# A change to a kernel

A Trainium2 kernel in raw Bass for eight cores. Each change is traced through the code before it is run; then its result is given, and at the end why.

## The inputs

From the reference program:

~~~python
kernel_name = 'mk_recurrent_d1_jaxref_1024_a8fac0'
~~~

The reference program's inputs, by name, type and shape, before any split over the cores:

~~~text
L0_attn_hidden_states: float32 [16, 2048, 1024]
L0_attn_x0_mu: float32 [1024]
L0_attn_x0_w: float32 [160, 1024]
L0_attn_x2_w: float32 [1024, 160]
L0_attn_x_bias: float32 [5, 1024]
L0_attn_r_w: float32 [512, 1024]
L0_attn_w_w1: float32 [64, 1024]
L0_attn_w_w2: float32 [512, 64]
L0_attn_w_b2: float32 [512]
L0_attn_k_w: float32 [512, 1024]
L0_attn_v_w: float32 [1024, 1024]
L0_attn_g_w: float32 [1024, 1024]
L0_attn_bonus: float32 [4, 128]
L0_attn_gn_w: float32 [1024]
L0_attn_gn_b: float32 [1024]
L0_attn_o_w: float32 [1024, 1024]
L0_ffn_w_gate: int32 [3072, 1024]
L0_ffn_w_up: int32 [3072, 1024]
L0_ffn_w_down: int32 [1024, 3072]
~~~

## The kernel

This version passes the check below. Parts that the changes do not touch are left out, as marked.

~~~python
import numpy as np
import concourse.bass as bass
import concourse.mybir as mybir
from concourse.bass_utils import run_bass_kernel_spmd
F32 = mybir.dt.float32
BF16 = mybir.dt.bfloat16
I32 = mybir.dt.int32
U8 = mybir.dt.uint8
AF = mybir.ActivationFunctionType
ALU = mybir.AluOpType
AX = mybir.AxisListType
B, L, D = 16, 2048, 1024
NCORES = 8
SPC = B // NCORES
T = 512
NMT = L // T
NST = T // 128
NC = D // 128
KD, VD, NH, DK, DV, CH = 512, 1024, 4, 128, 256, 32
GLR, LR, HHID = 64, 32, 3072
NHC = HHID // 128
EPS = 1e-5
INV127 = 1.0 / 127.0
NCH = T // CH
W33 = NCH * 33
def host_consts():
    t = np.arange(128)
    sel = np.tile((t[:, None] < t[None, :]).astype(np.uint8), (1, NH))
    sm = np.ones((128, NCH, 33), np.float32)
    sm[:, :, 0] = 0.0
    return {"c_ident": np.eye(128, dtype=np.float32), "c_sel": sel,
            "c_smask": sm.reshape(128, W33)}
IR, IW, IK, IV, IG = 0, 1, 2, 3, 4
X0_ORDER = [IW, IR, IK, IV, IG, IW, IW, IW]
def host_weights(inp):
    d = {}
    def lhsT_tiles(w):
        o, i = w.shape
        return np.ascontiguousarray(w.T.reshape(i // 128, 128, o).transpose(1, 0, 2))
    def halves(w):
        return np.stack([lhsT_tiles(w[0:512]), lhsT_tiles(w[512:1024])])
# ... lines 42 to 69 left out
    wd = np.asarray(inp["L0_ffn_w_down"])
    gu = np.stack([wg.reshape(NHC, 128, NC, 128).transpose(0, 3, 2, 1),
                   wu.reshape(NHC, 128, NC, 128).transpose(0, 3, 2, 1)], axis=2)
    d["w_gu"] = np.ascontiguousarray(gu)
    d["w_fd"] = np.ascontiguousarray(
        wd.T.reshape(NHC, 128, 2, 512).transpose(2, 1, 0, 3))
    return d
WSHAPES = {
# ... lines 78 to 83 left out
    "w_gnw": ([128, D], F32), "w_gnb": ([128, D], F32),
    "w_x0mu": ([128, NC], F32),
    "w_gu": ([NHC, 128, 2, NC, 128], I32), "w_fd": ([2, 128, NHC, 512], I32),
    "c_ident": ([128, 128], F32), "c_sel": ([128, NH * 128], U8),
    "c_smask": ([128, W33], F32),
}
N_MT = SPC * NMT
LAST = N_MT - 1
NGU = 4
RING = ["r", "k", "v0", "v1", "g0", "g1", "o0", "o1"]
LAST_CAST_GU = [3 if h < NGU else 2 + (h + h // 4) % 4 for h in range(NHC)]
LAST_CAST_RING = [3, 3, 3, 3, 4, 4, 1, 1]
LAST_CAST_WD = [[0, 0, 0, 0], [0, 0, 0, 0]]
LAST_CAST = 5
MIX_POS = {IW: 0, IR: 1, IK: 2, IV: 3, IG: 4}
XIN_SLOT = {IW: 0, IR: 1, IK: 0, IV: 1, IG: 0}
def tally(uses):
    casts = plain = kept = 0
    for i, last in uses:
        if i <= last:
            casts += 1
            kept += i == last
        else:
            plain += 1
    return casts, plain, kept
def gu_counts(it, hc):
    return tally([(i, LAST_CAST_GU[h]) for i in range(it + 1)
                  for h in range(hc % NGU, NHC, NGU) if (i, h) <= (it, hc)])
def ring_counts(it, j):
    return tally([(i, LAST_CAST_RING[h]) for i in range(it + 1)
                  for h in range(j % 4, 8, 4) if (i, h) <= (it, j)])
def wd_counts(it, half, g):
    return tally([(i, LAST_CAST_WD[h][g]) for i in range(it + 1)
                  for h in range(2) if (i, h) <= (it, half)])
def build_program():
    nc = bass.Bass("TRN2", target_bir_lowering=False)
    x_d = nc.dram_tensor("x", [SPC, L, D], F32, kind="ExternalInput").ap()
    out_d = nc.dram_tensor("out", [SPC, L, D], F32, kind="ExternalOutput").ap()
    wdr = {n: nc.dram_tensor(n, shp, dt, kind="ExternalInput").ap()
           for n, (shp, dt) in WSHAPES.items()}
    kept_gu = nc.dram_tensor("kept_gu", [NHC, 128, 2, NC, 128], BF16).ap()
    kept_ring = nc.dram_tensor("kept_ring", [8, 128, NC, 512], BF16).ap()
    kept_wd = nc.dram_tensor("kept_wd", [2, 4, 128, 6, 512], BF16).ap()
    ring_src = [wdr["w_r"], wdr["w_k"], wdr["w_v"][0], wdr["w_v"][1],
                wdr["w_g"][0], wdr["w_g"][1], wdr["w_o"][0], wdr["w_o"][1]]
    A = nc.alloc_sbuf_tensor
    sb_ring = A("sb_ring", [128, 4, NC, 512], BF16)
    sb_wx0 = A("sb_wx0", [128, NC, 256], BF16)
    sb_ww1 = A("sb_ww1", [128, NC, GLR], BF16)
# ... lines 133 to 141 left out
    sb_smask = A("sb_smask", [128, W33], BF16)
    sb_wd = A("sb_wd", [128, NHC, 512], BF16)
    sb_gu = A("sb_gu", [128, NGU, 2, NC, 128], BF16)
    sb_hall = A("sb_hall", [128, NHC, T], BF16)
    sb_xnT = A("sb_xnT", [128, NC, T], BF16)
    sb_dT = A("sb_dT", [128, NC, T], BF16)
# ... lines 148 to 204 left out
    PB = [nc.alloc_psum_tensor("PB%d" % i, [128, 512], F32) for i in range(8)]
    GB = [PB[0], PB[2]]
    UB = [PB[1], PB[3]]
    PM = PB[4:8]
# ... lines 209 to 214 left out
    sems = {}
    def S(name):
        if name not in sems:
            sems[name] = nc.alloc_semaphore(name)
        return sems[name]
    (d_id, d_cst, d_x0w, d_x2w, d_w2c, d_gn) = (
        S("d_" + n) for n in ("id", "cst", "x0w", "x2w", "w2c", "gn"))
    d_x = [S("d_x0"), S("d_x1")]
    d_res = [S("d_res%d" % t) for t in range(NST)]
    d_out = [S("d_out%d" % t) for t in range(NST)]
    d_gu = [S("d_gu%d" % i) for i in range(NGU)]
    d_ring = [S("d_ring%d" % i) for i in range(4)]
    d_wd = [S("d_wd%d" % i) for i in range(4)]
    l_gu = [S("l_gu%d" % i) for i in range(NGU)]
    l_ring = [S("l_ring%d" % i) for i in range(4)]
    l_wd = [S("l_wd%d" % i) for i in range(4)]
    k_gu = [S("k_gu%d" % i) for i in range(NGU)]
    k_ring = [S("k_ring%d" % i) for i in range(4)]
    k_wd = [S("k_wd%d" % i) for i in range(4)]
    (a_stat, a_x5, a_silu, a_h1, a_q, a_k, a_we, a_exE, a_exI, a_exS, a_dd,
     a_v, a_g, a_D, a_ksT, a_ogT) = (S("a_" + n) for n in (
         "stat", "x5", "silu", "h1", "q", "k", "we", "exE", "exI", "exS", "dd",
         "v", "g", "D", "ksT", "ogT"))
    (v_init, v_xnt, v_xnT, v_xin0, v_mx, v_xin, v_h, v_qk, v_dg, v_scan, v_suf,
     v_fac, v_S, v_o, v_sel, v_bn, v_og, v_sg, v_out) = (
         S("v_" + n) for n in (
             "init", "xnt", "xnT", "xin0", "mx", "xin", "h", "qk", "dg", "scan",
             "suf", "fac", "S", "o", "sel", "bn", "og", "sg", "out"))
    (t_xn, t_gu, t_x0, t_mx, t_w1, t_r, t_k, t_w2, t_dg, t_v, t_g, t_mt, t_ks,
     t_ow, t_wd, t_D, t_og, t_O) = (S("t_" + n) for n in (
         "xn", "gu", "x0", "mx", "w1", "r", "k", "w2", "dg", "v", "g", "mt",
         "ks", "ow", "wd", "D", "og", "O"))
# ... lines 247 to 254 left out
        def _(e):
            for s_ in all_sems[0::5]:
                e.sem_clear(s_)
        @pre.gpsimd
        def _(e):
            for s_ in all_sems[1::5]:
                e.sem_clear(s_)
        @pre.scalar
        def _(e):
            for s_ in all_sems[2::5]:
                e.sem_clear(s_)
        @pre.vector
        def _(e):
            for s_ in all_sems[3::5]:
                e.sem_clear(s_)
        @pre.tensor
        def _(e):
            for s_ in all_sems[4::5]:
                e.sem_clear(s_)
    def tok(it, t):
        s, m = divmod(it, NMT)
        return s, slice(m * T + t * 128, m * T + (t + 1) * 128)
    def out_banks(it, t):
        return PB[2:4] if it == LAST and t == 2 else P_o
    def d_unit(u):
        return (u % 4, u // 4)
    def sync_program(e):
        def load_x(it, j):
            n = 4 * it + j
            s, ts = tok(it, j)
            if it == 0:
                e.dma_start(x_first[j], x_d[s, ts, :]).then_inc(
                    d_x[j] if j < 2 else d_xp[j - 2], 16)
                return
            if j < 2:
                e.wait_ge(t_v, 8 * it)
            else:
                e.wait_ge(v_xnt, n - 1)
            e.dma_start(x_ln[j % 2], x_d[s, ts, :]).then_inc(d_x[j % 2], 16)
        def load_res(it, t):
            s, ts = tok(it, t)
            if t < 2:
                e.wait_ge(t_g, 8 * (it + 1))
            else:
                e.wait_ge(t_D, 8 * it + 5)
            e.dma_start(res[t], x_d[s, ts, :]).then_inc(d_res[t], 16)
        def store_out(it, t):
            s, ts = tok(it, t)
            e.wait_ge(v_out, 4 * it + t + 1)
            if it == LAST and t == 3:
                e.dma_start(out_d[s, ts, 0:512], res[t][:, 0:512]
                            ).then_inc(d_out[t], 16)
                e.wait_ge(v_out, 4 * it + t + 2)
                e.dma_start(out_d[s, ts, 512:1024], res[t][:, 512:1024]
                            ).then_inc(d_out[t], 16)
                return
            e.dma_start(out_d[s, ts, :], res[t]).then_inc(d_out[t], 16)
        def replicate_x5(it, n):
            if n == IG:
                e.wait_ge(t_mx, 10 * it + 2 * MIX_POS[IR] + 2)
            else:
                e.wait_ge(a_x5, it + 1)
            for j in range(4):
                e.dma_start(x5_rep[n][32 * j:32 * j + 32, :], x5_src[n]
                            ).then_inc(d_rep[n], 16)
        def keep_gu(it, hc):
            if it != LAST_CAST_GU[hc]:
                return
            e.wait_ge(d_gu[hc % NGU], 16 * gu_counts(it, hc)[0])
            e.dma_start(kept_gu[hc], sb_gu[:, hc % NGU]
                        ).then_inc(k_gu[hc % NGU], 16)
        def keep_ring(it, j):
            if it != LAST_CAST_RING[j]:
                return
            e.wait_ge(d_ring[j % 4], 32 * ring_counts(it, j)[0])
            e.dma_start(kept_ring[j], sb_ring[:, j % 4]
                        ).then_inc(k_ring[j % 4], 16)
        def keep_wd(it, half, g):
            if it != LAST_CAST_WD[half][g]:
                return
            e.wait_ge(d_wd[g], 32 * wd_counts(it, half, g)[0])
            e.dma_start(kept_wd[half, g], sb_wd[:, 6 * g:6 * g + 6, :]
                        ).then_inc(k_wd[g], 16)
        for j in range(NST):
            load_x(0, j)
        e.dma_start(sb_x0mu[:], wdr["w_x0mu"]).then_inc(d_cst, 16)
        e.dma_start(sb_xb[:], wdr["w_xb"]).then_inc(d_cst, 16)
        e.dma_start(sb_sel[:], wdr["c_sel"]).then_inc(d_cst, 16)
        for it in range(N_MT):
            nxt = it + 1 < N_MT
            keep_gu(it, 4)
            keep_gu(it, 5)
            replicate_x5(it, IR)
            replicate_x5(it, IK)
            replicate_x5(it, IV)
# ... lines 350 to 360 left out
            for hc in range(17, 22):
                keep_gu(it, hc)
            if nxt:
                load_x(it + 1, 0)
                load_x(it + 1, 1)
            keep_ring(it, 5)
            keep_gu(it, 22)
            keep_gu(it, 23)
            load_res(it, 0)
            load_res(it, 1)
            if nxt:
                load_x(it + 1, 2)
            for g in range(4):
                keep_wd(it, 0, g)
            if nxt:
                load_x(it + 1, 3)
            keep_ring(it, 6)
            keep_ring(it, 7)
            if nxt:
                for hc in range(4):
                    keep_gu(it + 1, hc)
            load_res(it, 2)
            load_res(it, 3)
            store_out(it, 0)
            for g in range(4):
                keep_wd(it, 1, g)
            store_out(it, 1)
            if nxt:
                keep_ring(it + 1, 0)
                keep_ring(it + 1, 1)
            store_out(it, 2)
            store_out(it, 3)
        for t in range(NST):
            e.wait_ge(d_out[t], 16 * (N_MT + t // 3))
    def pool_program(e):
        def cast_gu(it, hc):
            if it > LAST_CAST_GU[hc]:
                return
            n = it * NHC + hc
            sl = hc % NGU
            if n >= NGU:
                e.wait_ge(t_gu, n - NGU + 1)
                kept = gu_counts(*divmod(n - NGU, NHC))[2]
                if kept:
                    e.wait_ge(k_gu[sl], 16 * kept)
            e.dma_start(sb_gu[:, sl], wdr["w_gu"][hc],
                        max_dma_last_dim=8192).then_inc(d_gu[sl], 16)
        def cast_ring(it, j, p):
            if it > LAST_CAST_RING[j]:
                return
            sl = j % 4
            if p:
                e.dma_start(sb_ring[:, sl, 4:8], ring_src[j][:, 4:8],
                            max_dma_last_dim=8192).then_inc(d_ring[sl], 16)
                return
            if j < 2 and it:
                e.wait_ge(t_g, 8 * it - 4 + 4 * j)
            elif j < 4 and it:
                e.wait_ge(t_O, 4 * it)
            elif j == 4:
                e.wait_ge(t_r, it + 1)
            elif j == 5:
                e.wait_ge(t_k, it + 1)
            elif j >= 6:
                e.wait_ge(t_v, 8 * it + 4 * (j - 5))
            kept = ring_counts(it, j)[2] - (it == LAST_CAST_RING[j])
            if kept:
                e.wait_ge(k_ring[sl], 16 * kept)
            e.dma_start(sb_ring[:, sl, 0:4], ring_src[j][:, 0:4],
                        max_dma_last_dim=8192).then_inc(d_ring[sl], 16)
        def cast_wd(it, half, g, p):
            if it > LAST_CAST_WD[half][g]:
                return
            c0 = 6 * g + 3 * p
            if p:
                e.dma_start(sb_wd[:, c0:c0 + 3, :],
                            wdr["w_fd"][half, :, c0:c0 + 3, :],
                            max_dma_last_dim=8192).then_inc(d_wd[g], 16)
                return
            k = 2 * it + half
            if k:
                if g < 3:
                    e.wait_ge(t_wd, 3 * (k - 1) + g + 1)
                else:
                    e.wait_ge(t_D, 4 * k)
            kept = wd_counts(it, half, g)[2] - (it == LAST_CAST_WD[half][g])
            if kept:
                e.wait_ge(k_wd[g], 16 * kept)
            e.dma_start(sb_wd[:, c0:c0 + 3, :],
                        wdr["w_fd"][half, :, c0:c0 + 3, :],
                        max_dma_last_dim=8192).then_inc(d_wd[g], 16)
        def ln_rstd(it, j):
            n = 4 * it + j
            st = sb_ls[:, j, :]
            lr = sb_lr[:, j, :]
            if it == 0 and j % 2 == 0:
                e.wait_ge(v_lbn, j // 2 + 1)
                e.tensor_scalar(out=lr[:, 3:4], in0=lr[:, 1:2], scalar1=EPS,
                                scalar2=None, op0=ALU.add).then_inc(p_var, 1)
                e.wait_ge(p_var, n + 1)
                e.tensor_tensor(out=lr[:, 4:5], in0=lr[:, 3:4],
                                in1=sb_mh[:, 0:1], op=ALU.pow).then_inc(p_ln, 1)
                return
            stats = n - 1 if it else j // 2 + 1
            e.wait_ge(a_stat, stats)
            if it:
                e.wait_ge(v_xnt, n - 3)
            e.tensor_scalar(out=lr[:, 0:1], in0=st[:, 0:1], scalar1=1.0 / D,
                            scalar2=None, op0=ALU.mult)
            e.tensor_scalar(out=lr[:, 1:2], in0=st[:, 1:2], scalar1=1.0 / D,
                            scalar2=EPS, op0=ALU.mult, op1=ALU.add
                            ).then_inc(p_mean, 1)
            e.wait_ge(p_mean, stats)
            e.tensor_tensor(out=lr[:, 2:3], in0=lr[:, 0:1], in1=lr[:, 0:1],
                            op=ALU.mult).then_inc(p_msq, 1)
            e.wait_ge(p_msq, stats)
            e.tensor_tensor(out=lr[:, 3:4], in0=lr[:, 1:2], in1=lr[:, 2:3],
                            op=ALU.subtract).then_inc(p_var, 1)
            e.wait_ge(p_var, n + 1)
            e.tensor_tensor(out=lr[:, 4:5], in0=lr[:, 3:4], in1=sb_mh[:, 0:1],
                            op=ALU.pow).then_inc(p_ln, 1)
        def gn_rstd(it, t):
            n = 4 * it + t
            e.wait_ge(v_bn, n + 1)
            if n:
                e.wait_ge(v_og, n)
            e.tensor_scalar(out=sb_ve[:], in0=sb_mv[:, :, 1], scalar1=EPS,
                            scalar2=None, op0=ALU.add).then_inc(p_ve, 1)
            e.wait_ge(p_ve, n + 1)
            e.tensor_tensor(out=sb_rs[:], in0=sb_ve[:], in1=sb_mh[:],
                            op=ALU.pow).then_inc(p_gn, 1)
        e.memset(sb_mh[:], -0.5).then_inc(p_init, 1)
        e.dma_start(sb_id[:], wdr["c_ident"]).then_inc(d_id, 16)
        ln_rstd(0, 0)
        cast_gu(0, 0)
        cast_gu(0, 1)
        ln_rstd(0, 1)
        e.dma_start(sb_wx0[:], wdr["w_x0"]).then_inc(d_x0w, 16)
        ln_rstd(0, 2)
        e.dma_start(sb_wx2[:], wdr["w_x2"]).then_inc(d_x2w, 16)
        cast_gu(0, 2)
        ln_rstd(0, 3)
        e.dma_start(sb_ww1[:], wdr["w_w1"]).then_inc(d_x2w, 16)
        cast_gu(0, 3)
        cast_ring(0, 0, 0)
        cast_ring(0, 0, 1)
        cast_gu(0, 4)
        cast_gu(0, 5)
        e.dma_start(sb_ww2[:], wdr["w_w2"]).then_inc(d_w2c, 16)
        e.dma_start(sb_u[:], wdr["w_u"]).then_inc(d_w2c, 16)
        e.dma_start(sb_smask[:], wdr["c_smask"]).then_inc(d_w2c, 16)
        cast_gu(0, 6)
        cast_gu(0, 7)
# ... lines 514 to 523 left out
        cast_gu(0, 14)
        cast_ring(0, 3, 0)
        cast_gu(0, 15)
        cast_ring(0, 3, 1)
        cast_gu(0, 16)
        cast_ring(0, 4, 0)
        cast_gu(0, 17)
        cast_gu(0, 18)
        cast_ring(0, 4, 1)
        e.dma_start(sb_gnw[:], wdr["w_gnw"]).then_inc(d_gn, 16)
        e.dma_start(sb_gnb[:], wdr["w_gnb"]).then_inc(d_gn, 16)
        cast_gu(0, 19)
        cast_wd(0, 0, 0, 0)
        cast_gu(0, 20)
        cast_ring(0, 5, 0)
        cast_gu(0, 21)
        cast_gu(0, 22)
        cast_ring(0, 5, 1)
        cast_gu(0, 23)
        cast_wd(0, 0, 0, 1)
        for g in range(1, 4):
            cast_wd(0, 0, g, 0)
            cast_wd(0, 0, g, 1)
        for it in range(N_MT):
            nxt = it + 1 < N_MT
            if it:
                for hc in range(4, 8):
                    cast_gu(it, hc)
                for j in range(2, 6):
                    for p in range(2):
                        cast_ring(it, j, p)
                        cast_gu(it, 4 * j + 2 * p)
                        cast_gu(it, 4 * j + 2 * p + 1)
            else:
                for j in (6, 7):
                    cast_ring(0, j, 0)
                    cast_ring(0, j, 1)
            if it == 1:
                for j in (6, 7):
                    cast_ring(1, j, 0)
                    cast_ring(1, j, 1)
            if nxt:
                ln_rstd(it + 1, 0)
                if it:
                    for hc in range(4):
                        cast_gu(it + 1, hc)
            for t in range(NST):
                if nxt and t < 3:
                    ln_rstd(it + 1, t + 1)
                gn_rstd(it, t)
                if t == 1:
                    for g in range(4):
                        cast_wd(it, 1, g, 0)
                        cast_wd(it, 1, g, 1)
                if t == 2 and it == 0:
                    for hc in range(4):
                        cast_gu(1, hc)
                if t == 2 and nxt:
                    for j in (0, 1):
                        cast_ring(it + 1, j, 0)
                        cast_ring(it + 1, j, 1)
    def scalar_program(e):
        def load_gu(it, hc):
            if it >= N_MT or it <= LAST_CAST_GU[hc]:
                return
            sl = hc % NGU
            kept = gu_counts(it, hc)[2]
            if it <= LAST_CAST + 1:
                e.wait_ge(k_gu[sl], 16 * kept)
            e.dma_start(sb_gu[:, sl], kept_gu[hc]).then_inc(l_gu[sl], 16)
        def load_ring(it, j):
            if it >= N_MT or it <= LAST_CAST_RING[j]:
                return
            sl = j % 4
            kept = ring_counts(it, j)[2]
            if it <= LAST_CAST + 1:
                e.wait_ge(k_ring[sl], 16 * kept)
            e.dma_start(sb_ring[:, sl], kept_ring[j]).then_inc(l_ring[sl], 16)
        def load_wd(it, half, g):
            if it >= N_MT or it <= LAST_CAST_WD[half][g]:
                return
            k = 2 * it + half
            if g < 3:
                e.wait_ge(t_wd, 3 * (k - 1) + g + 1)
            if it <= LAST_CAST + 1:
                e.wait_ge(k_wd[g], 16 * wd_counts(it, half, g)[2])
            e.dma_start(sb_wd[:, 6 * g:6 * g + 6, :], kept_wd[half, g]
                        ).then_inc(l_wd[g], 16)
        def ln_stat(it, j):
            n = 4 * it + j
            if it:
                src = x_ln[j % 2]
                e.wait_ge(d_x[j % 2], 16 * (n // 2))
                e.wait_ge(p_ln, n - 3)
                e.wait_ge(v_h, NHC * it)
            else:
                src = x_first[j]
                e.wait_ge(d_x[1] if j == 1 else d_xp[1], 16)
            e.drain()
            e.activation(out=junk, in_=src, func=AF.Copy,
                         bias=0.0, scale=1.0, accum_out=sb_ls[:, j, 0:1])
            e.drain()
            e.activation(out=junk, in_=src, func=AF.Square,
                         accum_out=sb_ls[:, j, 1:2]).then_inc(a_stat, 1)
        def silu_gu(it, hc):
            p = hc % 2
            n = it * NHC + hc
            e.wait_ge(t_gu, n + 1)
            if n >= 2:
                e.wait_ge(v_h, n - 1)
            e.activation(out=sb_scr[:, p, :], in_=GB[p][:], func=AF.Silu,
                         bias=0.0, scale=INV127).then_inc(a_silu, 1)
            load_gu(*divmod(n + NGU, NHC))
        def silu_down(it, u):
            t, half = d_unit(u)
            e.wait_ge(t_D, 8 * it + u + 1)
            if u == 0 and it:
                e.wait_ge(v_sg, 4 * it)
            e.activation(out=gff[:, t * D + half * 512:t * D + half * 512 + 512],
                         in_=PB[u % 2][:], func=AF.Silu, bias=0.0, scale=INV127
                         ).then_inc(a_D, 1)
        def copy_ksT(it, t):
            e.wait_ge(t_ks, 4 * it + t + 1)
            e.activation(out=sb_ksT[:].rearrange("p h t -> p (h t)"),
                         in_=P_tr[:, 0:512], func=AF.Copy, bias=0.0, scale=1.0
                         ).then_inc(a_ksT, 1)
        def copy_ogT(it, t):
            n = 4 * it + t
            e.wait_ge(t_og, n + 1)
            if n:
                e.wait_ge(t_O, n)
            e.activation(out=sb_ogT[:].rearrange("p c t -> p (c t)"), in_=P_og,
                         func=AF.Copy, bias=0.0, scale=1.0).then_inc(a_ogT, 1)
# ... lines 657 to 697 left out
        silu_gu(0, 1)
        for it in range(N_MT):
            nxt = it + 1 < N_MT
            e.wait_ge(t_x0, it + 1)
            e.activation(out=sb_x5[:, 0, :], in_=PM[2][:], func=AF.Tanh)
# ... lines 703 to 736 left out
            for half in range(2):
                for t in range(NST):
                    e.wait_ge(t_v, 8 * it + 4 * half + t + 1)
                    if half == 0 and t == 0 and it:
                        e.wait_ge(v_o, 4 * it)
                    e.activation(out=sb_v[:, t, half * 512:half * 512 + 512],
# ... lines 743 to 748 left out
            for hc in range(19, 24):
                silu_gu(it, hc)
                if hc in (20, 22):
                    load_ring(it, hc // 2 - 4)
            if nxt:
                ln_stat(it + 1, 0)
            for half in range(2):
                if half == 1:
                    copy_ksT(it, 0)
                for t in range(NST):
                    e.wait_ge(t_g, 8 * it + 4 * half + t + 1)
                    e.activation(out=sb_gate[:, t, half * 512:half * 512 + 512],
                                 in_=PM[t][:], func=AF.Silu).then_inc(a_g, 1)
                load_ring(it + 1, half)
            for t in range(NST):
                if nxt and t < 3:
                    ln_stat(it + 1, t + 1)
                if t >= 2:
# ... lines 767 to 784 left out
    def vector_program(e):
        def make_h(it, hc):
            p = hc % 2
            n = it * NHC + hc
            e.wait_ge(a_silu, n + 1)
            if hc == 0 and it:
                e.wait_ge(t_D, 8 * it)
            e.scalar_tensor_tensor(out=sb_hall[:, hc, :], in0=UB[p][:],
                                   scalar=INV127, in1=sb_scr[:, p, :],
                                   op0=ALU.mult, op1=ALU.mult).then_inc(v_h, 1)
        def ln_xnt(it, j):
            n = 4 * it + j
            e.wait_ge(p_ln, n + 1)
            if n >= 2:
                e.wait_ge(t_xn, n - 1)
            e.tensor_scalar(out=xnt[j % 2],
                            in0=x_ln[j % 2] if it else x_first[j],
                            scalar1=sb_lr[:, j, 0:1], op0=ALU.subtract,
                            scalar2=sb_lr[:, j, 4:5], op1=ALU.mult
                            ).then_inc(v_xnt, 1)
        def copy_xnT(it, j):
            n = 4 * it + j
            e.wait_ge(t_xn, n + 1)
            if j == 0 and it:
                e.wait_ge(t_gu, NHC * it)
            e.tensor_copy(out=sb_xnT[:, :, j * 128:(j + 1) * 128],
                          in_=P_tr.rearrange("p (c t) -> p c t", c=NC)
                          ).then_inc(v_xnT, 1)
# ... lines 813 to 835 left out
        def mix_half(it, n, half):
# ... lines 837 to 839 left out
            if half == 0:
                if n == IW:
                    if it:
                        e.wait_ge(t_g, 8 * it)
                        e.wait_ge(d_out[0], 16 * it)
                        e.wait_ge(d_out[1], 16 * it)
# ... lines 846 to 859 left out
        def mix_sum(it, n):
            p = XIN_SLOT[n]
            e.drain()
            e.tensor_tensor(out=sb_xin[:, p], in0=sb_xin[:, p], in1=sb_xnT[:],
                            op=ALU.add).then_inc(v_xin, 1)
        def bcast(g):
            return g.unsqueeze(2).broadcast_to([128, NH * NCH, CH])
        def chunks(x):
            return x[:].rearrange("p h (c j) -> p (h c) j", j=CH)
        def flat(x):
            return x[:].rearrange("p h t -> p (h t)")
        def qk_product(it):
            e.wait_ge(a_q, 4 * it + 4)
            e.wait_ge(a_k, 4 * it + 4)
            if it:
                e.wait_ge(t_mt, 4 * it)
            e.tensor_tensor(out=flat(sb_x64), in0=flat(sb_q), in1=flat(sb_k),
                            op=ALU.mult).then_inc(v_qk, 1)
        def clear_pads(it):
            e.memset(sb_wc[:, :, :, 0:1], 0.0)
        def copy_diag(it):
            e.wait_ge(t_dg, it + 1)
            e.tensor_copy(out=sb_diag[:], in_=PM[3][:, 0:16]).then_inc(v_dg, 1)
# ... lines 883 to 928 left out
            def half_blocks(x, half):
                return x[:].rearrange("p h (b f j) -> p (h b) f j", f=2, j=64
                                      )[:, :, half, :].rearrange(
                                          "p b (c j) -> p b c j", j=CH)
# ... lines 933 to 945 left out
        def select_scores(it, t):
            e.wait_ge(t_mt, 4 * it + t + 1)
            if it == 0 and t == 0:
                e.wait_ge(d_cst, 48)
            e.copy_predicated(out=sb_mt[:].rearrange("p h t -> p (h t)"),
                              mask=sb_sel[:], data=P_mt[:]).then_inc(v_sel, 1)
        def update_state(it, t):
            e.wait_ge(t_ow, 4 * it + t + 1)
            for h in range(NH):
                e.scalar_tensor_tensor(
                    out=sb_S[:, h, :], in0=sb_S[:, h, :],
                    scalar=sb_GS[:, 4 * h + t:4 * h + t + 1],
                    in1=P_w[h // 2][:, 256 * (h % 2):256 * (h % 2) + 256],
                    op0=ALU.mult, op1=ALU.add)
            e.drain()
            e.tensor_copy(out=sb_Sb[:].rearrange("p h v -> p (h v)"),
                          in_=sb_S[:].rearrange("p h v -> p (h v)")
                          ).then_inc(v_S, 1)
        def evac_o(it, t):
            for h in range(NH):
                i = e.scalar_tensor_tensor(
                    out=o_sb[:, 256 * h:256 * h + 256],
                    in0=sb_v[:, t, 256 * h:256 * h + 256],
                    scalar=sb_diag[:, 4 * t + h:4 * t + h + 1],
                    in1=P_o[h // 2][:, 256 * (h % 2):256 * (h % 2) + 256],
                    op0=ALU.mult, op1=ALU.add)
            i.then_inc(v_o, 1)
# ... lines 973 to 1038 left out
        def first_stat(j):
            e.wait_ge(d_x[j] if j < 2 else d_xp[j - 2], 16)
            e.bn_stats(out=sb_bs[:, 2 * (j % 2), :], in_=x_first[j][:, 0:512])
            e.bn_stats(out=sb_bs[:, 2 * (j % 2) + 1, :],
                       in_=x_first[j][:, 512:1024])
            e.drain()
            e.bn_aggr(out=sb_lr[:, j, 0:2],
                      in_=sb_bs[:, 2 * (j % 2):2 * (j % 2) + 2, :].rearrange(
                          "p a b -> p (a b)")).then_inc(v_lbn, 1)
# ... lines 1048 to 1054 left out
        make_h(0, 1)
        for it in range(N_MT):
            nxt = it + 1 < N_MT
            mix_half(it, IW, 0)
            make_h(it, 2)
# ... lines 1060 to 1096 left out
            make_h(it, 23)
            if nxt:
                ln_xnt(it + 1, 0)
            select_scores(it, 0)
            for t in range(NST):
                update_state(it, t)
                evac_o(it, t)
                if nxt:
                    copy_xnT(it + 1, t)
                if t < 3:
                    select_scores(it, t + 1)
                group_norm(it, t)
                if nxt and t < 3:
                    ln_xnt(it + 1, t + 1)
                if t >= 2:
                    output(it, t - 2)
            if nxt:
                shift_and_xin0(it + 1)
                make_h(it + 1, 0)
            output(it, 2)
            if nxt:
                make_h(it + 1, 1)
            output(it, 3)
    def tensor_program(e):
        def xn_transpose(it, j):
# ... lines 1122 to 1125 left out
            if it:
                e.wait_ge(a_ksT, 4 * (it - 1) + j + 1)
            elif j >= 2:
                e.wait_ge(v_xnT, n - 1)
            dst = P_tr if it else P_first[j % 2]
            for c in range(NC):
                i = e.transpose(dst[:, c * 128:(c + 1) * 128],
                                xnt[j % 2][:, c * 128:(c + 1) * 128], sb_id[:])
            i.then_inc(t_xn, 1)
        def gate_up(it, hc):
            p = hc % 2
            n = it * NHC + hc
            sl = n % NGU
            casts, plain, _ = gu_counts(it, hc)
            if it <= LAST_CAST_GU[hc]:
                e.wait_ge(d_gu[sl], 16 * casts)
            else:
                e.wait_ge(l_gu[sl], 16 * plain)
            if hc < 2:
                e.wait_ge(v_xnT, 4 * (it + 1))
                if it:
                    e.wait_ge(a_D, 8 * it - 1)
                    e.wait_ge(v_sel, 4 * it)
            else:
                e.wait_ge(v_h, n - 1)
            for c in range(NC):
                e.matmul(GB[p][:], sb_gu[:, sl, 0, c, :], sb_xnT[:, c, :],
                         start=(c == 0), stop=(c == NC - 1))
            if hc == 0 and it:
                e.wait_ge(a_D, 8 * it)
            for c in range(NC):
                i = e.matmul(UB[p][:], sb_gu[:, sl, 1, c, :], sb_xnT[:, c, :],
                             start=(c == 0), stop=(c == NC - 1))
            i.then_inc(t_gu, 1)
        def wait_ring(it, j):
            casts, plain, _ = ring_counts(it, j)
            if it <= LAST_CAST_RING[j]:
                e.wait_ge(d_ring[j % 4], 32 * casts)
            else:
                e.wait_ge(l_ring[j % 4], 16 * plain)
        def wait_wd(it, half, g):
            casts, plain, _ = wd_counts(it, half, g)
            if it <= LAST_CAST_WD[half][g]:
                e.wait_ge(d_wd[g], 32 * casts)
            else:
                e.wait_ge(l_wd[g], 16 * plain)
        def mix_round(it, n, half):
            if half:
                e.wait_ge(v_mx, 40 * it + 8 * MIX_POS[n] + 4)
            elif n != IW:
                e.wait_ge(d_rep[n], 64 * (it + 1))
            for j in range(4):
                if n == IW:
                    x5 = sb_x5[32 * j:32 * j + 32, min(j, 1), :]
                else:
                    x5 = x5_rep[n][32 * j:32 * j + 32, :]
                i = e.matmul(PM[j][:], sb_wx2[32 * j:32 * j + 32, n, half, :],
                             x5, start=True, stop=True,
                             tile_position=(32 * j, 0))
            i.then_inc(t_mx, 1)
        def wait_xin(it, n):
            e.wait_ge(v_xin, 5 * it + MIX_POS[n] + 1)
        def scores(it, t):
            if t == 0:
                e.wait_ge(v_fac, it + 1)
                e.wait_ge(v_h, NHC * (it + 1))
            else:
                e.wait_ge(v_sel, 4 * it + t)
            b = 128 * t
            for h in range(NH):
                o0 = 128 * h
                for c in range(4):
                    q0 = b + 32 * c
                    e.matmul(P_mt[32 * c:32 * c + 32, o0 + 32 * c:o0 + 32 * c + 32],
                             sb_ke[:, h, q0:q0 + 32], sb_q[:, h, q0:q0 + 32],
                             start=True, stop=True, tile_position=(0, 32 * c),
                             skip_group_check=True)
                for c in (0, 2):
                    q0 = b + 32 * c
                    e.matmul(P_mt[32 * c:32 * c + 32,
                                  o0 + 32 * c + 32:o0 + 32 * c + 64],
                             sb_k[:, h, q0:q0 + 32], sb_q[:, h, q0 + 32:q0 + 64],
                             start=True, stop=True, tile_position=(0, 32 * c),
                             skip_group_check=True)
                i = e.matmul(P_mt[0:64, o0 + 64:o0 + 128],
                             sb_x64[:, h, b:b + 64], sb_x64[:, h, b + 64:b + 128],
                             start=True, stop=True, tile_position=(0, 0),
                             skip_group_check=True)
            i.then_inc(t_mt, 1)
        def ks_transpose(it, t):
            if t == 0:
                e.wait_ge(v_h, NHC * (it + 1))
            elif it + 1 < N_MT:
                e.wait_ge(v_xnT, 4 * (it + 1) + t)
            else:
                e.wait_ge(a_ksT, 4 * it + t)
            for h in range(NH):
                i = e.transpose(P_tr[:, h * 128:(h + 1) * 128],
                                sb_ks[:, h, 128 * t:128 * t + 128], sb_id[:])
            i.then_inc(t_ks, 1)
        def out_and_kv(it, t):
# ... lines 1227 to 1233 left out
            for h in range(NH):
                po = P_o[h // 2][:, 256 * (h % 2):256 * (h % 2) + 256]
                vv = sb_v[:, t, h * 256:(h + 1) * 256]
                if t == 0:
                    e.wait_ge(a_g, 8 * it + 5 + h // 2)
                e.matmul(po, sb_mt[:, h, :], vv, start=True, stop=False,
                         skip_group_check=True)
                e.matmul(po, sb_qt[:, h, 128 * t:128 * t + 128], sb_Sb[:, h, :],
                         start=False, stop=True, skip_group_check=True)
            for h in range(NH):
                pw = P_w[h // 2][:, 256 * (h % 2):256 * (h % 2) + 256]
                if t == 0:
                    e.wait_ge(a_g, 8 * it + 7 + h // 2)
                i = e.matmul(pw, sb_ksT[:, h, :],
                             sb_v[:, t, h * 256:(h + 1) * 256],
                             start=True, stop=True, skip_group_check=True)
            i.then_inc(t_ow, 1)
        def down_first(it, u):
            t, half = d_unit(u)
            if u >= 2:
                e.wait_ge(a_D, 8 * it + u - 1)
            for hc in range(12):
                if hc % 6 == 0 and t == 0:
                    wait_wd(it, half, hc // 6)
                i = e.matmul(PB[u % 2][:], sb_hall[:, hc, 128 * t:128 * t + 128],
                             sb_wd[:, hc, :], start=(hc == 0), stop=False,
                             skip_group_check=True)
                if t == 3 and hc % 6 == 5:
                    i.then_inc(t_wd, 1)
        def down_second(it, u):
            t, half = d_unit(u)
            for hc in range(12, NHC):
                if hc % 6 == 0 and t == 0:
                    wait_wd(it, half, hc // 6)
                i = e.matmul(PB[u % 2][:], sb_hall[:, hc, 128 * t:128 * t + 128],
                             sb_wd[:, hc, :], start=False, stop=(hc == NHC - 1),
                             skip_group_check=True)
                if t == 3 and hc == 17:
                    i.then_inc(t_wd, 1)
            i.then_inc(t_D, 1)
        def og_transpose(it, t):
            s = min(t + 2, 3)
            e.wait_ge(v_og, 4 * it + t + 1)
            e.wait_ge(v_S, 4 * it + s + 1)
            if t == 3 or (it == LAST and t == 2):
                e.wait_ge(a_ogT, 4 * it + t)
            for c in range(NC):
                i = e.transpose(P_og[:, c * 128:(c + 1) * 128],
                                sb_gate[:, t, c * 128:(c + 1) * 128], sb_id[:])
            i.then_inc(t_og, 1)
        def out_proj(it, t):
            po = out_banks(it, t)
            e.wait_ge(a_ogT, 4 * it + t + 1)
            e.wait_ge(v_o, 4 * it + min(t + 2, 3) + 1)
            if it == LAST and t == 2:
                e.wait_ge(a_ksT, 4 * it + 4)
                e.wait_ge(v_sel, 4 * it + 4)
            elif it == LAST and t == 3:
                e.wait_ge(v_sg, 4 * it + 2)
            elif t >= 2:
                e.wait_ge(v_sg, 4 * it + t)
            for half in range(2):
                wait_ring(it, 6 + half)
                for c in range(NC):
                    i = e.matmul(po[half][:], sb_ogT[:, c, :],
                                 sb_ring[:, 2 + half, c, :], start=(c == 0),
                                 stop=(c == NC - 1), skip_group_check=True)
                if it == LAST and t == 3 and half == 0:
                    i.then_inc(t_O, 1)
            i.then_inc(t_O, 1)
# ... lines 1304 to 1307 left out
        for it in range(N_MT):
            nxt = it + 1 < N_MT
            e.wait_ge(v_xin0, it + 1)
            if it == 0:
                e.wait_ge(d_x0w, 16)
            else:
                e.wait_ge(a_ogT, 4 * it)
            for c in range(NC):
# ... lines 1316 to 1324 left out
            if it == 0:
                e.wait_ge(d_x2w, 32)
            else:
                e.wait_ge(v_sg, 4 * it)
            mix_round(it, IW, 0)
# ... lines 1330 to 1347 left out
            for kt in range(4):
                for c in range(NC):
                    i = e.matmul(PM[kt][:],
                                 sb_ring[:, 0, c, kt * 128:(kt + 1) * 128],
                                 sb_xin[:, 1, c, :], start=(c == 0),
                                 stop=(c == NC - 1))
# ... lines 1354 to 1363 left out
            for kt in range(4):
                for c in range(NC):
                    i = e.matmul(PM[kt][:],
                                 sb_ring[:, 1, c, kt * 128:(kt + 1) * 128],
                                 sb_xin[:, 0, c, :], start=(c == 0),
                                 stop=(c == NC - 1))
# ... lines 1370 to 1396 left out
            for half in range(2):
                wait_ring(it, 2 + half)
                for t in range(NST):
                    if half == 0:
                        e.wait_ge(a_we, 4 * it + t + 1)
                    else:
                        e.wait_ge(a_v, 8 * it + t + 1)
                    for c in range(NC):
                        i = e.matmul(PM[t][:],
                                     sb_xin[:, 1, c, 128 * t:128 * t + 128],
                                     sb_ring[:, 2 + half, c, :], start=(c == 0),
                                     stop=(c == NC - 1))
                    i.then_inc(t_v, 1)
# ... lines 1410 to 1418 left out
            for half in range(2):
# ... lines 1420 to 1423 left out
                for t in range(NST):
                    if half == 1:
                        e.wait_ge(a_g, 8 * it + t + 1)
                    for c in range(NC):
                        i = e.matmul(PM[t][:],
                                     sb_xin[:, 0, c, 128 * t:128 * t + 128],
                                     sb_ring[:, half, c, :], start=(c == 0),
                                     stop=(c == NC - 1))
                    i.then_inc(t_g, 1)
            for t in range(NST):
                out_and_kv(it, t)
                if nxt:
                    xn_transpose(it + 1, t)
                if t < 3:
                    scores(it, t + 1)
                if it == 0 and t == 2:
                    og_transpose(0, 0)
                    ks_transpose(0, 3)
                    out_proj(0, 0)
                    down_first(0, 4)
                    down_second(0, 4)
                    down_first(0, 5)
                    down_second(0, 5)
                    continue
                down_first(it, 2 * t)
                if t >= 2:
                    og_transpose(it, t - 2)
                down_second(it, 2 * t)
                if t < 3:
                    ks_transpose(it, t + 1)
                if t >= 2:
                    out_proj(it, t - 2)
                if t == 3 and not nxt:
                    og_transpose(it, 2)
                down_first(it, 2 * t + 1)
                if t == 3 and not nxt:
                    out_proj(it, 2)
                    og_transpose(it, 3)
                down_second(it, 2 * t + 1)
            if nxt:
                og_transpose(it, 2)
                gate_up(it + 1, 0)
# ... lines 1466 to 1476 left out
def kernel(**inputs):
# ... lines 1478 to 1482 left out
    for nm, (shp, dt) in WSHAPES.items():
        src = wts[nm] if nm in wts else cons[nm]
        base[nm] = np.ascontiguousarray(src)
    in_maps = []
# ... lines 1487 to 1494 left out
~~~

## The check

Each version is built for the chip and then run in the instruction-level simulator with its race detector on. The run must end, and the outputs must be finite and agree with the reference within bounds. A version can fail by a data race, a semaphore race, a deadlock, NaN or inf, wrong values, a read of memory that it has not written, or a refusal by the build. The simulator fills memory that was never written with NaN and refuses most reads of bytes that still belong to an earlier tile.

## Change 1, to the kernel above

~~~diff
--- before.py
+++ after.py
@@ -93,7 +93,6 @@
 RING = ["r", "k", "v0", "v1", "g0", "g1", "o0", "o1"]
 LAST_CAST_GU = [3 if h < NGU else 2 + (h + h // 4) % 4 for h in range(NHC)]
 LAST_CAST_RING = [3, 3, 3, 3, 4, 4, 1, 1]
-LAST_CAST_WD = [[0, 0, 0, 0], [0, 0, 0, 0]]
 LAST_CAST = 5
 MIX_POS = {IW: 0, IR: 1, IK: 2, IV: 3, IG: 4}
 XIN_SLOT = {IW: 0, IR: 1, IK: 0, IV: 1, IG: 0}
@@ -112,9 +111,6 @@
 def ring_counts(it, j):
     return tally([(i, LAST_CAST_RING[h]) for i in range(it + 1)
                   for h in range(j % 4, 8, 4) if (i, h) <= (it, j)])
-def wd_counts(it, half, g):
-    return tally([(i, LAST_CAST_WD[h][g]) for i in range(it + 1)
-                  for h in range(2) if (i, h) <= (it, half)])
 def build_program():
     nc = bass.Bass("TRN2", target_bir_lowering=False)
     x_d = nc.dram_tensor("x", [SPC, L, D], F32, kind="ExternalInput").ap()
@@ -224,13 +220,13 @@
     d_out = [S("d_out%d" % t) for t in range(NST)]
     d_gu = [S("d_gu%d" % i) for i in range(NGU)]
     d_ring = [S("d_ring%d" % i) for i in range(4)]
-    d_wd = [S("d_wd%d" % i) for i in range(4)]
+    d_wd = [[S("d_wd%d%d" % (h, i)) for i in range(4)] for h in range(2)]
     l_gu = [S("l_gu%d" % i) for i in range(NGU)]
     l_ring = [S("l_ring%d" % i) for i in range(4)]
     l_wd = [S("l_wd%d" % i) for i in range(4)]
     k_gu = [S("k_gu%d" % i) for i in range(NGU)]
     k_ring = [S("k_ring%d" % i) for i in range(4)]
-    k_wd = [S("k_wd%d" % i) for i in range(4)]
+    k_wd = [[S("k_wd%d%d" % (h, i)) for i in range(4)] for h in range(2)]
     (a_stat, a_x5, a_silu, a_h1, a_q, a_k, a_we, a_exE, a_exI, a_exS, a_dd,
      a_v, a_g, a_D, a_ksT, a_ogT) = (S("a_" + n) for n in (
          "stat", "x5", "silu", "h1", "q", "k", "we", "exE", "exI", "exS", "dd",
@@ -278,6 +274,12 @@
         return PB[2:4] if it == LAST and t == 2 else P_o
     def d_unit(u):
         return (u % 4, u // 4)
+    def wd_place(it, half, g):
+        if it or not half:
+            return sb_wd[:, 6 * g:6 * g + 6, :]
+        if g < 2:
+            return sb_ring[:, g, 0:6, :]
+        return sb_wd[:, 6 * g - 12:6 * g - 6, :]
     def sync_program(e):
         def load_x(it, j):
             n = 4 * it + j
@@ -330,11 +332,11 @@
             e.dma_start(kept_ring[j], sb_ring[:, j % 4]
                         ).then_inc(k_ring[j % 4], 16)
         def keep_wd(it, half, g):
-            if it != LAST_CAST_WD[half][g]:
+            if it:
                 return
-            e.wait_ge(d_wd[g], 32 * wd_counts(it, half, g)[0])
-            e.dma_start(kept_wd[half, g], sb_wd[:, 6 * g:6 * g + 6, :]
-                        ).then_inc(k_wd[g], 16)
+            e.wait_ge(d_wd[half][g], 32)
+            e.dma_start(kept_wd[half, g], wd_place(it, half, g)
+                        ).then_inc(k_wd[half][g], 16)
         for j in range(NST):
             load_x(0, j)
         e.dma_start(sb_x0mu[:], wdr["w_x0mu"]).then_inc(d_cst, 16)
@@ -374,6 +376,8 @@
                 keep_wd(it, 0, g)
             if nxt:
                 load_x(it + 1, 3)
+            keep_wd(it, 1, 0)
+            keep_wd(it, 1, 1)
             keep_ring(it, 6)
             keep_ring(it, 7)
             if nxt:
@@ -382,8 +386,8 @@
             load_res(it, 2)
             load_res(it, 3)
             store_out(it, 0)
-            for g in range(4):
-                keep_wd(it, 1, g)
+            keep_wd(it, 1, 2)
+            keep_wd(it, 1, 3)
             store_out(it, 1)
             if nxt:
                 keep_ring(it + 1, 0)
@@ -413,7 +417,10 @@
                 e.dma_start(sb_ring[:, sl, 4:8], ring_src[j][:, 4:8],
                             max_dma_last_dim=8192).then_inc(d_ring[sl], 16)
                 return
-            if j < 2 and it:
+            if j < 2 and it == 1:
+                e.wait_ge(t_wd, 4 + j)
+                e.wait_ge(k_wd[1][j], 16)
+            elif j < 2 and it:
                 e.wait_ge(t_g, 8 * it - 4 + 4 * j)
             elif j < 4 and it:
                 e.wait_ge(t_O, 4 * it)
@@ -428,27 +435,17 @@
                 e.wait_ge(k_ring[sl], 16 * kept)
             e.dma_start(sb_ring[:, sl, 0:4], ring_src[j][:, 0:4],
                         max_dma_last_dim=8192).then_inc(d_ring[sl], 16)
-        def cast_wd(it, half, g, p):
-            if it > LAST_CAST_WD[half][g]:
-                return
-            c0 = 6 * g + 3 * p
-            if p:
-                e.dma_start(sb_wd[:, c0:c0 + 3, :],
-                            wdr["w_fd"][half, :, c0:c0 + 3, :],
-                            max_dma_last_dim=8192).then_inc(d_wd[g], 16)
-                return
-            k = 2 * it + half
-            if k:
-                if g < 3:
-                    e.wait_ge(t_wd, 3 * (k - 1) + g + 1)
+        def cast_wd(half, g, p):
+            dst = wd_place(0, half, g)
+            if half and not p:
+                if g < 2:
+                    e.wait_ge(t_g, 4 + 4 * g)
                 else:
-                    e.wait_ge(t_D, 4 * k)
-            kept = wd_counts(it, half, g)[2] - (it == LAST_CAST_WD[half][g])
-            if kept:
-                e.wait_ge(k_wd[g], 16 * kept)
-            e.dma_start(sb_wd[:, c0:c0 + 3, :],
-                        wdr["w_fd"][half, :, c0:c0 + 3, :],
-                        max_dma_last_dim=8192).then_inc(d_wd[g], 16)
+                    e.wait_ge(t_wd, g - 1)
+                    e.wait_ge(k_wd[0][g - 2], 16)
+            e.dma_start(dst[:, 3 * p:3 * p + 3, :],
+                        wdr["w_fd"][half, :, 6 * g + 3 * p:6 * g + 3 * p + 3, :],
+                        max_dma_last_dim=8192).then_inc(d_wd[half][g], 16)
         def ln_rstd(it, j):
             n = 4 * it + j
             st = sb_ls[:, j, :]
@@ -533,17 +530,17 @@
         e.dma_start(sb_gnw[:], wdr["w_gnw"]).then_inc(d_gn, 16)
         e.dma_start(sb_gnb[:], wdr["w_gnb"]).then_inc(d_gn, 16)
         cast_gu(0, 19)
-        cast_wd(0, 0, 0, 0)
+        cast_wd(0, 0, 0)
         cast_gu(0, 20)
         cast_ring(0, 5, 0)
         cast_gu(0, 21)
         cast_gu(0, 22)
         cast_ring(0, 5, 1)
         cast_gu(0, 23)
-        cast_wd(0, 0, 0, 1)
+        cast_wd(0, 0, 1)
         for g in range(1, 4):
-            cast_wd(0, 0, g, 0)
-            cast_wd(0, 0, g, 1)
+            cast_wd(0, g, 0)
+            cast_wd(0, g, 1)
         for it in range(N_MT):
             nxt = it + 1 < N_MT
             if it:
@@ -567,18 +564,22 @@
                 if it:
                     for hc in range(4):
                         cast_gu(it + 1, hc)
+                else:
+                    for g in range(2):
+                        cast_wd(1, g, 0)
+                        cast_wd(1, g, 1)
             for t in range(NST):
                 if nxt and t < 3:
                     ln_rstd(it + 1, t + 1)
                 gn_rstd(it, t)
-                if t == 1:
-                    for g in range(4):
-                        cast_wd(it, 1, g, 0)
-                        cast_wd(it, 1, g, 1)
+                if t == 1 and it == 0:
+                    for g in range(2, 4):
+                        cast_wd(1, g, 0)
+                        cast_wd(1, g, 1)
                 if t == 2 and it == 0:
                     for hc in range(4):
                         cast_gu(1, hc)
-                if t == 2 and nxt:
+                if t == (2 if it else 3) and nxt:
                     for j in (0, 1):
                         cast_ring(it + 1, j, 0)
                         cast_ring(it + 1, j, 1)
@@ -600,13 +601,16 @@
                 e.wait_ge(k_ring[sl], 16 * kept)
             e.dma_start(sb_ring[:, sl], kept_ring[j]).then_inc(l_ring[sl], 16)
         def load_wd(it, half, g):
-            if it >= N_MT or it <= LAST_CAST_WD[half][g]:
+            if it == 0:
                 return
             k = 2 * it + half
-            if g < 3:
+            if k == 2 and g < 2:
+                e.wait_ge(t_D, 8)
+                e.wait_ge(k_wd[1][g + 2], 16)
+            elif g < 3:
                 e.wait_ge(t_wd, 3 * (k - 1) + g + 1)
             if it <= LAST_CAST + 1:
-                e.wait_ge(k_wd[g], 16 * wd_counts(it, half, g)[2])
+                e.wait_ge(k_wd[half][g], 16)
             e.dma_start(sb_wd[:, 6 * g:6 * g + 6, :], kept_wd[half, g]
                         ).then_inc(l_wd[g], 16)
         def ln_stat(it, j):
@@ -1164,11 +1168,10 @@
             else:
                 e.wait_ge(l_ring[j % 4], 16 * plain)
         def wait_wd(it, half, g):
-            casts, plain, _ = wd_counts(it, half, g)
-            if it <= LAST_CAST_WD[half][g]:
-                e.wait_ge(d_wd[g], 32 * casts)
+            if it == 0:
+                e.wait_ge(d_wd[half][g], 32)
             else:
-                e.wait_ge(l_wd[g], 16 * plain)
+                e.wait_ge(l_wd[g], 16 * (2 * it - 1 + half))
         def mix_round(it, n, half):
             if half:
                 e.wait_ge(v_mx, 40 * it + 8 * MIX_POS[n] + 4)
@@ -1248,6 +1251,8 @@
                              sb_v[:, t, h * 256:(h + 1) * 256],
                              start=True, stop=True, skip_group_check=True)
             i.then_inc(t_ow, 1)
+        def wd_col(it, half, hc):
+            return wd_place(it, half, hc // 6)[:, hc % 6, :]
         def down_first(it, u):
             t, half = d_unit(u)
             if u >= 2:
@@ -1256,7 +1261,7 @@
                 if hc % 6 == 0 and t == 0:
                     wait_wd(it, half, hc // 6)
                 i = e.matmul(PB[u % 2][:], sb_hall[:, hc, 128 * t:128 * t + 128],
-                             sb_wd[:, hc, :], start=(hc == 0), stop=False,
+                             wd_col(it, half, hc), start=(hc == 0), stop=False,
                              skip_group_check=True)
                 if t == 3 and hc % 6 == 5:
                     i.then_inc(t_wd, 1)
@@ -1266,7 +1271,8 @@
                 if hc % 6 == 0 and t == 0:
                     wait_wd(it, half, hc // 6)
                 i = e.matmul(PB[u % 2][:], sb_hall[:, hc, 128 * t:128 * t + 128],
-                             sb_wd[:, hc, :], start=False, stop=(hc == NHC - 1),
+                             wd_col(it, half, hc), start=False,
+                             stop=(hc == NHC - 1),
                              skip_group_check=True)
                 if t == 3 and hc == 17:
                     i.then_inc(t_wd, 1)
@@ -1437,10 +1443,10 @@
                 if t < 3:
                     scores(it, t + 1)
                 if it == 0 and t == 2:
+                    down_first(0, 4)
                     og_transpose(0, 0)
                     ks_transpose(0, 3)
                     out_proj(0, 0)
-                    down_first(0, 4)
                     down_second(0, 4)
                     down_first(0, 5)
                     down_second(0, 5)
~~~

### Trace

1. The hunks in order.
 - `LAST_CAST_WD` and `wd_counts` go away.
 - `d_wd` and `k_wd` become `[half][g]`, eight semaphores each.
 - New `wd_place`: at it 0, half 1, groups 0 and 1 sit in `sb_ring` slots 0 and 1 (c 0:6), and groups 2 and 3 in `sb_wd` 0:6 and 6:12.
 - `keep_wd` runs at it 0 only; half 1 g0 and g1 move before the o rings, with g2 and g3 after `store_out(0,0)`.
 - `cast_ring` gets new waits for j<2 at it 1.
 - `cast_wd(half, g, p)` gets new waits, and its half-1 calls split: g0 and g1 before the t loop, g2 and g3 at t 1. The it-1 ring casts go to t 3.
 - `load_wd` has new waits and loses its `it >= N_MT` test; `wait_wd` uses constants.
 - `wd_col` gives the matmul operand, and `down_first(0, 4)` moves ahead of `og_transpose(0, 0)`.

2. Shapes and names. `sb_ring[:, g, 0:6, :]` is [128,6,512] BF16, like `sb_wd[:, 6g:6g+6, :]`. `dst[:, 3p:3p+3, :]` matches the source slice [128,3,512]. The DMA casts I32 to BF16 from the gpsimd queue, where the Trainium skill says casts belong (DMA page). `wd_col` gives [128,512] for TensorE from SBUF, as before. Columns: hc 12 gives g 2, `sb_wd` 0; hc 23 gives g 3, column 11. The half-1 cast of g 2 writes the same place, since 6*2-12 = 0. Semaphores grow by eight; the printed names come to roughly 120, under the 256 on the core, of which some are reserved.

3. Is ring slot 0 or 1 still read when the wd cast overwrites it? At it 0 slot 0 holds j=4 (g0) and slot 1 j=5 (g1). PE raises `t_g` four times per half, so 4 ends slot 0's readers and 8 ends slot 1's. `cast_wd` has `e.wait_ge(t_g, 4 + 4 * g)`: 4 and 8. The keep DMAs of j=4 and 5 run at it 4, so none reads the slots here. Part p=1 follows p=0 on the same queue, so the wait covers it.

4. `sb_wd` 0:12 is overwritten by half 1, g 2 and 3. Unit 3 (t 3, half 0) raises `t_wd` to 1 at hc 5 and 2 at hc 11. The waits are `t_wd >= g - 1`, so 1 and 2, plus `k_wd[0][0]` or `[1]` at 16. Matmuls complete in program order, so units 0 to 2 are covered, and the keep DMA has finished reading.

5. Consumers. `wait_wd(0, 1, g)` waits `d_wd[half][g]` at 32, the full sum of two casts of 16; an early partial count of either cannot reach 32. `keep_wd` waits the same. Only those two casts feed each semaphore. For it ≥ 1, `l_wd[g]` gets one 16 per half from it 1 half 0: the waits are 16*1 at (1,0), 16*2 at (1,1), and 16*14 at (7,1), which is the 14th load. The numbers agree.

6. Slot reuse by it 1's r and k. Unit 7 (half 1, t 3) raises `t_wd` to 4 at hc 5 and 5 at hc 11. `cast_ring(1, j, 0)` waits `t_wd >= 4 + j` and `k_wd[1][j] >= 16`, which covers PE and the keep DMA. Columns 6:8 of the slot were last read by gate matmuls; Pool itself waited `t_g` 4 and 8 earlier. The old wd write is ordered through PE's `d_wd` wait. `d_ring` counts are untouched: `ring_counts(1,0)` counts (0,r), (0,g0), (1,r), hence three casts and 96.

7. Loads at it 1 half 0. Group 0 overwrites what g 2 of half 1 occupied, and group 1 what g 3 occupied. `t_D >= 8` ends unit 7, and `k_wd[1][g + 2]` ends their keeps; `k_wd[0][g]` then covers the DRAM copy. Group 2 waits `t_wd >= 6` while its bytes were last read in half 0 (`t_wd` 3). Group 3 has no PE wait in the function; the calls lie in unprinted lines of the scalar program. Its bytes are now last read by half 0 of it 0, earlier than before the change, so whatever ordering the call site gave is weaker only in need. The wait `k_wd[0][3]` remains. At it 1 half 1, k is 3 and `t_wd` 7, 8, 9 match half 0 of it 1.

8. Does `t_D >= 8` in place of `t_wd >= 4` block ScalarE in a cycle? At it 0, t 3, PE runs `down_first(0, 7)` then `down_second(0, 7)`, with nothing between. `wait_wd` is called only for t == 0, and the a_D wait (6) is at the start of unit 7. From `t_wd` 4 to `t_D` 8 PE meets no wait, so the longer wait always resolves. The k waits: the old code wanted both halves' keeps (32) on `k_wd[g]`, so dependence on the keeps after `store_out(0,0)` already existed.

9. Without `it >= N_MT`, could `load_wd(8, 0, g)` be issued? The call site is unprinted. If it were, k = 16 needs `t_wd` 46 to 48, and sixteen halves give 48; `half` is 0 or 1 and the kept bytes exist. No PE reader would follow. If it is not issued, the output is not hurt.

10. Pool order. Before the t loop of it 0: rings 6 and 7 (`t_v` 4, 8), `ln_rstd(1, 0)`, then wd g0 and g1 waiting `t_g` 8. Does `t_g` 8 need anything Pool issues later? It needs ring 5 (cast earlier) and a_g; ScalarE's `ln_stat(1, 0)` needs only p_ln 1 and v_h 24 and data. `ln_stat(1, 1)` comes after the gate loop. No cycle there. At t 1, g2 and g3 wait `k_wd[0][0..1]`; sync reaches those after `load_x(1, 2)` (v_xnt 5, from `ln_xnt(1, 0)`, already enabled).

11. Sync's moved keeps follow `load_x(1, 3)`, waiting v_xnt 6, i.e. `ln_xnt(1, 1)`, fed by `ln_rstd(1, 1)` at Pool t 0. Their data come from casts issued before that. The later pair waits `d_wd[1][2..3]`, cast at Pool t 1 before `store_out(0, 0)` can pass. Pool's t 3 ring casts wait unit 7, which PE reaches without ring (1, 0); `cast_gu(1, 0..3)` stay at t 2.

12. PE's moved `down_first(0, 4)` waits a_D 3 and d_wd of g0 and g1. Could ScalarE hold unit 2's silu behind `copy_ogT(0, 0)`, which now comes after? The ordinary path at t 2 already runs `down_first(it, 4)` with a_D 8*it+3 before `og_transpose(it, 0)`. The ScalarE loop's t ≥ 2 branch is unprinted, but unit 2 belongs to t 1, where `copy_ogT` has no place. The open group in PB[0] shares no bank with the og, ks or out_proj targets in that ordinary interleaving, which puts `og_transpose` and, at LAST, `out_proj` between partial sums too. `down_second(0, 4)` waits g2 and g3, enabled by Pool t 1 without need of later PE work.

13. Weighing. No fault is met in the printed lines. The riskiest new access is the half-1 weight in ring slots 0 and 1, overwritten by `cast_ring(1, j)`; `e.wait_ge(t_wd, 4 + j)` with `e.wait_ge(k_wd[1][j], 16)` closes it. The remaining doubt is the unprinted order of ScalarE's calls. The forecast is a pass.

Verdict before the run: it passes the check (chance of passing: 88 in 100).

### Result

The version passed the check. It also gave the right result on a Trainium2 chip.

## Why change 1 passed

A near version failed with a semaphore race:

~~~text
SemaphoreRace: Pool (I-789) waits for semaphore $152 k_wd0 >= 16, which can be met by SP (I-234) (incremented it to 16) and also by SP (I-244) (incremented it to 32): on hardware the wait may pass after either.
~~~

From that version to this one:

~~~diff
--- before.py
+++ after.py
@@ -227,5 +227,5 @@
     k_gu = [S("k_gu%d" % i) for i in range(NGU)]
     k_ring = [S("k_ring%d" % i) for i in range(4)]
-    k_wd = [S("k_wd%d" % i) for i in range(4)]
+    k_wd = [[S("k_wd%d%d" % (h, i)) for i in range(4)] for h in range(2)]
     (a_stat, a_x5, a_silu, a_h1, a_q, a_k, a_we, a_exE, a_exI, a_exS, a_dd,
      a_v, a_g, a_D, a_ksT, a_ogT) = (S("a_" + n) for n in (
@@ -337,5 +337,5 @@
             e.wait_ge(d_wd[half][g], 32)
             e.dma_start(kept_wd[half, g], wd_place(it, half, g)
-                        ).then_inc(k_wd[g], 16)
+                        ).then_inc(k_wd[half][g], 16)
         for j in range(NST):
             load_x(0, j)
@@ -420,5 +420,5 @@
             if j < 2 and it == 1:
                 e.wait_ge(t_wd, 4 + j)
-                e.wait_ge(k_wd[j], 32)
+                e.wait_ge(k_wd[1][j], 16)
             elif j < 2 and it:
                 e.wait_ge(t_g, 8 * it - 4 + 4 * j)
@@ -443,5 +443,5 @@
                 else:
                     e.wait_ge(t_wd, g - 1)
-                    e.wait_ge(k_wd[g - 2], 16)
+                    e.wait_ge(k_wd[0][g - 2], 16)
             e.dma_start(dst[:, 3 * p:3 * p + 3, :],
                         wdr["w_fd"][half, :, 6 * g + 3 * p:6 * g + 3 * p + 3, :],
@@ -607,9 +607,9 @@
             if k == 2 and g < 2:
                 e.wait_ge(t_D, 8)
-                e.wait_ge(k_wd[g + 2], 32)
+                e.wait_ge(k_wd[1][g + 2], 16)
             elif g < 3:
                 e.wait_ge(t_wd, 3 * (k - 1) + g + 1)
             if it <= LAST_CAST + 1:
-                e.wait_ge(k_wd[g], 32)
+                e.wait_ge(k_wd[half][g], 16)
             e.dma_start(sb_wd[:, 6 * g:6 * g + 6, :], kept_wd[half, g]
                         ).then_inc(l_wd[g], 16)
~~~

The change lets both halves' keep DMAs of one group be in flight without an order between them. In the kernel before the change half 1's cast into `sb_wd` group g waited for half 0's keep first, since `cast_wd` had `e.wait_ge(k_wd[g], 16 * kept)`, so the second increment came after that wait. Now half 1's groups 0 and 1 go into `sb_ring` slots 0 and 1, and `keep_wd(it, 1, 0)` follows `keep_wd(it, 0, g)` on SP with no wait between them for that earlier keep to complete.

The near version kept one `k_wd[g]`. Pool's `e.wait_ge(k_wd[g - 2], 16)`, meant for half 0's keep before `sb_wd` columns 0:6 are overwritten, could be met after half 1's keep: the message names `k_wd0 >= 16` with SP (I-234) and SP (I-244). I-234, which brings the count to 16, is half 0's keep, since SP issues `keep_wd(it, 0, 0)` first; I-244 is half 1's. The DMA page says two DMAs in flight on one semaphore can fill each other's count.

Here `k_wd = [[S("k_wd%d%d" % (h, i)) ...` gives each keep its own semaphore, with one increment of 16 each, so `e.wait_ge(k_wd[0][g - 2], 16)` has one meaning. `d_wd[half][g]`, already split in the near version, likewise counts only one half's two casts. The space is safe through `t_g` 4 and 8, then `t_wd` 4 and 5 with `k_wd[1][j]`.

The trace in hindsight. The forecast was right, but the deciding risk got little weight. Step 5 checked that only two casts feed each `d_wd[half][g]`; for `k_wd`, step 1 merely recorded the split, and steps 4, 6 and 7 used its counts without asking what one shared semaphore would do.

Step 8 touches the old count of 32 on `k_wd[g]`, which is right for the kernel before the change.

Recounted: `l_wd` 16*14 at (7,1), `t_wd` 48 after sixteen halves, `t_wd` 7, 8, 9 for k = 3, and 96 on `d_ring` for (1,0) all hold. 

Steps 7, 9 and 12 rest partly on left-out ScalarE lines: the `load_wd` calls and the t ≥ 2 branch. Step 12's bank argument also rests on the left-out definitions of `P_og`, `P_tr` and `P_o`: in the ordinary path no `ks_transpose` falls inside an open group, and `out_proj` does so only at LAST, inside unit 7's group in `PB[1]` and with `PB[2:4]` as its target. The pass settles those for the simulator; the chip result was also right.

To carry over. When a buffer is split so that two DMAs that used to be ordered by its reuse can now be in flight together, check that they no longer share a completion semaphore on which a wait means only the first.
